# A change to a kernel

A Trainium2 kernel in Tile for eight cores. Each change is traced through the code before it is run; then its result is given, and at the end why.

## The inputs

From the reference program:

~~~python
kernel_name = 'mk_seq_postln_d1_jaxref_r8_92af12'
~~~

The reference program's inputs, by name, type and shape, before any split over the cores:

~~~text
L0_attn_x: bfloat16 [8, 1024, 128]
L0_attn_gamma: bfloat16 [128]
L0_attn_beta: bfloat16 [128]
L0_attn_f_in_w: bfloat16 [512, 128]
L0_attn_f_conv_w: bfloat16 [256, 1, 4]
L0_attn_f_conv_b: bfloat16 [256]
L0_attn_f_xproj_w: bfloat16 [40, 256]
L0_attn_f_dt_w: bfloat16 [256, 8]
L0_attn_f_dt_b: bfloat16 [256]
L0_attn_f_A_log: bfloat16 [256, 16]
L0_attn_f_D: bfloat16 [256]
L0_attn_f_out_w: bfloat16 [128, 256]
L0_attn_b_in_w: bfloat16 [512, 128]
L0_attn_b_conv_w: bfloat16 [256, 1, 4]
L0_attn_b_conv_b: bfloat16 [256]
L0_attn_b_xproj_w: bfloat16 [40, 256]
L0_attn_b_dt_w: bfloat16 [256, 8]
L0_attn_b_dt_b: bfloat16 [256]
L0_attn_b_A_log: bfloat16 [256, 16]
L0_attn_b_D: bfloat16 [256]
L0_attn_b_out_w: bfloat16 [128, 256]
L0_ffn_Wg: bfloat16 [128, 8]
L0_ffn_bg: bfloat16 [8]
L0_ffn_W0: bfloat16 [8, 128, 512]
L0_ffn_b0: bfloat16 [8, 512]
L0_ffn_W1: bfloat16 [8, 128, 512]
L0_ffn_b1: bfloat16 [8, 512]
L0_ffn_W2: bfloat16 [8, 512, 128]
L0_ffn_b2: bfloat16 [8, 128]
~~~

## The kernel

This version passes the check below. Parts that the changes do not touch are left out, as marked.

~~~python
import concourse.bass as bass
import concourse.tile as tile
from concourse import mybir
F32 = mybir.dt.float32
FR = mybir.dt.float32r
BF = mybir.dt.bfloat16
HF = mybir.dt.float16
ACT = mybir.ActivationFunctionType
ALU = mybir.AluOpType
AX = mybir.AxisListType
EPS = 1e-5
T = 1024
K = 512
def input_shard_spec():
    return {"L0_attn_x": (("core_a", "core_b", "hbm"), None, None)}
def kernel(tc, ins, outs):
# ... lines 17 to 19 left out
    dirs = ("f", "b")
    def P_(d, name):
        return ins["L0_attn_%s_%s" % (d, name)]
    with (
        tc.sbuf_pool(name="const", bufs=1) as cp,
        tc.tile_pool(name="dram", bufs=1, space=bass.MemoryType.DRAM) as dp,
    ):
        ps_ctx = tc.psum_pool(name="ps", bufs=1)
        pp = ps_ctx.__enter__()
        mm_ctx = tc.psum_pool(name="psm", bufs=1)
        cur = [mm_ctx.__enter__(), dict(tag="mm", bufs=2)]
        def mmt(shape, dtype, name):
            return cur[0].tile(shape, dtype, name=name, **cur[1])
        psq_ctx = tc.psum_pool(name="psq", bufs=1)
        pq = psq_ctx.__enter__()
        X = [cp.tile([128, 4, 128], BF, name="X%d" % q) for q in range(2)]
        xv = x[0].rearrange("(q p c) d -> q p c d", p=128, c=4)
        inw, cw, xpw, dtw, alog, outw, vec, rows = {}, {}, {}, {}, {}, {}, {}, {}
        vlist = {"f": [("gamma", ins["L0_attn_gamma"][:].rearrange("(h p) -> h p", h=1), 1),
                       ("beta", ins["L0_attn_beta"][:].rearrange("(h p) -> h p", h=1), 1)],
                 "b": [("b0", ins["L0_ffn_b0"][:].rearrange("e (c p) -> (e c) p", p=128), 32),
                       ("b1", ins["L0_ffn_b1"][:].rearrange("e (c p) -> (e c) p", p=128), 32)]}
        for d in dirs:
            for nm in ("conv_b", "dt_b", "D"):
                vlist[d].append((d + nm, P_(d, nm)[:].rearrange("(h p) -> h p", h=2), 2))
            NV = sum(n for _, _, n in vlist[d])
            vec[d] = cp.tile([NV, 128], BF, name="vec" + d)
# ... lines 47 to 50 left out
            inw[d] = cp.tile([128, 4, 128], BF, name="inw" + d)
            cw[d] = cp.tile([128, 2, 4], BF, name="cw" + d)
            xpw[d] = cp.tile([40, 256], BF, name="xpw" + d)
            dtw[d] = cp.tile([128, 2, 8], BF, name="dtw" + d)
            alog[d] = cp.tile([128, 2, 16], BF, name="alog" + d)
            outw[d] = cp.tile([128, 256], BF, name="outw" + d)
        Wg = cp.tile([128, 8], BF, name="Wg")
        bgB = cp.tile([128, 8], BF, name="bgB")
        b2 = cp.tile([8, 128], BF, name="b2")
        def ld(eng, what, d=None, part=0):
            if what == "X":
                eng.dma_start(out=X[d][:], in_=xv[d])
            elif what == "inw":
                eng.dma_start(out=inw[d][:], in_=P_(d, "in_w")[:, :].rearrange("(c p) k -> p c k", p=128))
            elif what == "cw":
                eng.dma_start(out=cw[d][:], in_=P_(d, "conv_w")[:, 0, :].rearrange("(h p) j -> p h j", p=128))
            elif what == "xpw":
                eng.dma_start(out=xpw[d][:], in_=P_(d, "xproj_w")[:, :])
            elif what == "dtw":
                eng.dma_start(out=dtw[d][:], in_=P_(d, "dt_w")[:, :].rearrange("(h p) r -> p h r", p=128))
            elif what == "alog":
                eng.dma_start(out=alog[d][:], in_=P_(d, "A_log")[:, :].rearrange("(h p) n -> p h n", p=128))
            elif what == "outw":
                eng.dma_start(out=outw[d][:], in_=P_(d, "out_w")[:, :])
            elif what == "vec":
                for nm, ap, n in (vlist[d][:2] if part == 0 else vlist[d][2:]):
                    r0 = rows[nm][1]
                    eng.dma_start(out=vec[d][r0:r0 + n, :], in_=ap)
        EN = mybir.EngineType
        ms = tc.manual_schedule(engines={EN.PE, EN.Activation, EN.DVE, EN.Pool})
        ms.__enter__()
# ... lines 82 to 97 stand in the diff
        ld(nc.sync, "vec", "b", 1)
        ld(nc.sync, "xpw", "b")
        ld(nc.sync, "dtw", "b")
        ld(nc.sync, "outw", "b")
        nc.sync.dma_start(out=Wg[:], in_=ins["L0_ffn_Wg"][:, :])
        nc.sync.dma_start(out=bgB[:], in_=ins["L0_ffn_bg"][:].unsqueeze(0).to_broadcast([128, 8]))
        nc.sync.dma_start(out=b2[:], in_=ins["L0_ffn_b2"][:, :])
        Wg32 = cp.tile([128, 8], F32, name="Wg32")
        W0 = cp.tile([128, 8, 512], BF, name="W0")
        W1 = cp.tile([128, 8, 512], BF, name="W1")
        W2 = cp.tile([128, 8, 4, 128], BF, name="W2")
        ones = cp.tile([128, 128], BF, name="ones")
# ... lines 110 to 115 stand in the diff
        warm = pq.tile([128, 512], F32, name="warm", tag="Q1")
        def heat(n):
            for _ in range(n):
                nc.tensor.matmul(warm[:, 0:128], lhsT=ones[:], rhs=ones[:], start=True, stop=True)
        heat(30)
        identr = cp.tile([128, 128], FR, name="identr")
        nc.vector.tensor_copy(out=identr[:], in_=ident[:])
        ident32 = cp.tile([128, 128], F32, name="ident32")
        nc.vector.tensor_copy(out=ident32[:], in_=ident[:])
        xhi = cp.tile([128, T + 6], HF, name="xhi")
        xlo = cp.tile([128, T + 6], HF, name="xlo")
        for t in (xhi, xlo):
            nc.gpsimd.memset(t[:, 0:3], 0.0)
            nc.gpsimd.memset(t[:, T + 3:T + 6], 0.0)
        r = cp.tile([128, 8, 128], F32, name="r")
        vecT, aneg, dgD, outwT, chi, clo, zwT, xpT, dtT, hst = {}, {}, {}, {}, {}, {}, {}, {}, {}, {}
        c_dram = {(d, q): dp.tile([16, K], F32, name="cd%s%d" % (d, q)) for d in dirs for q in range(2)}
        u32, sz, dt, duT, BT = {}, {}, {}, {}, {}
        def col(nm, i=0):
            d, r0 = rows[nm]
            return vecT[d][:, r0 + i:r0 + i + 1]
# ... lines 137 to 148 stand in the diff
            zwT[d] = wp.tile([128, 2, 128], BF, name="zwT", bufs=2)
            xpT[d] = wp.tile([128, 2, 96], F32, name="xpT", bufs=2)
            dtT[d] = wp.tile([8, 2, 128], FR, name="dtT", bufs=2)
            aneg[d] = cp.tile([128, 2, 16], F32, name="aneg" + d)
# ... lines 153 to 166 stand in the diff
        def w_clo(d, h):
            nc.vector.tensor_tensor(out=clo[d][:, h, :, :].rearrange("p a b -> p (a b)"), in0=psw[(d, h)][:],
                                    in1=chi[d][:, h, :, :].rearrange("p a b -> p (a b)"), op=ALU.subtract)
        def w_tr(d, wt):
            wts[d] = wt
            for h in range(2):
                nc.tensor.transpose(wt[:, h * 128:(h + 1) * 128], inw[d][:, 2 + h, :], ident[:])
            for h in range(2):
                nc.tensor.transpose(wt[:, 512 + h * 40:552 + h * 40], xpw[d][:, h * 128:(h + 1) * 128], ident[0:40, 0:40])
            for h in range(2):
                nc.tensor.transpose(wt[0:8, 640 + h * 128:768 + h * 128], dtw[d][:, h, :], ident[:])
        def w_ev(d):
            wt = wts[d]
            tx = wt[:, 512:592].rearrange("p (h a) -> p h a", h=2)
            nc.scalar.copy(out=xpT[d][:, :, 0:8], in_=tx[:, :, 0:8])
            nc.scalar.copy(out=xpT[d][:, :, 32:96].rearrange("p h (a b) -> p h a b", a=2)[:, :, :, 0:16],
                           in_=tx[:, :, 8:40].rearrange("p h (a b) -> p h a b", a=2))
            nc.scalar.copy(out=dtT[d][:].rearrange("p h k -> p (h k)"), in_=wt[0:8, 640:896])
            nc.scalar.copy(out=zwT[d][:].rearrange("p h k -> p (h k)"), in_=wt[:, 0:256])
# ... lines 186 to 194 stand in the diff
        def ln_stat(q):
            st = wp.tile([128, 4, 6], F32, name="st", bufs=2)
            mv = mv_[q] = wp.tile([128, 4, 2], F32, name="mv", bufs=2)
            for c in range(4):
                nc.vector.bn_stats(out=st[:, c, :], in_=X[q][:, c, :])
# ... lines 200 to 207 stand in the diff
                nc.vector.tensor_scalar(out=xh[:, c, :], in0=X[q][:, c, :], scalar1=mv_[q][:, c, 0:1], scalar2=lns[q][:, c:c + 1],
                                        op0=ALU.subtract, op1=ALU.mult)
        def ln_tp(q, tp):
# ... lines 211 to 243 stand in the diff
            dt[key] = wp.tile([128, 2, K], F32, name="dt", bufs=2)
            duT[key] = wp.tile([128, 4, 256], FR, name="duT", bufs=2)
            BT[key] = wp.tile([128, 4, 16], F32, name="BT", bufs=3)
        def s_conv(d, q, h, ps, part):
            k = 0
            for wt, xt in ((chi, xhi), (clo, xhi), (chi, xlo)):
                for j in range(4):
                    o = 3 + q * K + (j - 3 if d == "f" else 3 - j)
                    if k in part:
                        nc.tensor.matmul(ps[:], lhsT=wt[d][:, h, j, :], rhs=xt[:, o:o + K], start=(k == 0), stop=(k == 11))
# ... lines 254 to 270 stand in the diff
            nc.scalar.activation(out=dt[(d, q)][:, h, :], in_=ps[:], func=ACT.Softplus, bias=col(d + "dt_b", h))
        def s_pb(d, q, pb, bc):
            for c in range(4):
                nc.tensor.transpose(pb[:, c, :], bc[32:48, c * 128:(c + 1) * 128], ident32[32:48, 32:48])
        def s_du(d, q, h, du):
            nc.vector.tensor_mul(out=du[:, h, :], in0=dt[(d, q)][:, h, :], in1=u32[(d, q)][:, h, :])
        def s_pt(h, du, pt):
            for c in range(4):
                nc.tensor.matmul(pt[:, c, :], lhsT=du[:, h, c * 128:(c + 1) * 128], rhs=identr[:], start=True, stop=True)
        def stage(d, q):
            key = (d, q)
            s_alloc(d, q)
            pu = []
            for h in range(2):
# ... lines 285 to 329 stand in the diff
        def norm(wp, src, dst, n, tag, late):
            st = wp.tile([128, n, 6], F32, name="st" + tag, bufs=1)
            mv = wp.tile([128, n, 2], F32, name="mv" + tag, bufs=1)
            for c in range(n):
                nc.vector.bn_stats(out=st[:, c, :], in_=src[:, c, :])
                if c % 2:
                    yield
            for c in range(n):
                nc.vector.bn_aggr(out=mv[:, c, :], in_=st[:, c, :])
            rs = wp.tile([128, n], F32, name="rs" + tag, bufs=1)
            nc.vector.tensor_scalar_add(rs[:], mv[:, :, 1], EPS)
            nc.gpsimd.tensor_tensor(out=rs[:], in0=rs[:], in1=mhalf[:, 0:n], op=ALU.pow)
            for _ in range(4 if late else 1):
                yield
            for c in range(n):
                nc.vector.tensor_scalar(out=dst[:, c, :], in0=src[:, c, :], scalar1=mv[:, c, 0:1], scalar2=rs[:, c:c + 1],
                                        op0=ALU.subtract, op1=ALU.mult)
# ... lines 347 to 349 left out
        def gating(th, gp):
            def tg(t):
                return dict(bufs=1) if gp is cp else dict(tag=t, bufs=1 if t == "dg" else 2)
            c0 = th * 4
            x1 = gp.tile([128, 4, 128], F32, name="x1%d" % th, **tg("chi"))
            yield from norm(gp, r[:, c0:c0 + 4, :], x1, 4, "a%d" % th, th == 0)
            if th == 0:
                yield
            tp = mmt([128, 4, 128], F32, "tp1")
            for c in range(4):
                nc.tensor.transpose(tp[:, c, :], x1[:, c, :], ident32[:])
# ... lines 361 to 364 left out
            nc.scalar.copy(out=xT32[:], in_=tp[:])
            yield
            xT = xTs[th] = gp.tile([128, 4, 128], HF, name="xT%d" % th, **tg("clo"))
            nc.scalar.copy(out=xT[:], in_=tp[:])
# ... lines 369 to 371 left out
            lg = mmt([128, 4, 8], F32, "lg")
# ... lines 373 to 378 left out
            nc.vector.tensor_tensor(out=ls[:], in0=lg[:], in1=bgB[:].unsqueeze(1).to_broadcast([128, 4, 8]), op=ALU.add)
# ... lines 380 to 388 left out
            nc.vector.scalar_tensor_tensor(out=e1[:], in0=ls[:], scalar=2.0, in1=sm[:].to_broadcast([128, 4, 8]),
                                           op0=ALU.mult, op1=ALU.subtract)
# ... lines 391 to 396 left out
            nc.scalar.activation(out=e1[:], in_=e1[:], func=ACT.Tanh, scale=0.5)
# ... lines 398 to 400 left out
            nc.vector.scalar_tensor_tensor(out=e1[:], in0=e1[:], scalar=1.0, in1=rep[:], op0=ALU.add, op1=ALU.mult)
            wgt = wgts[th] = gp.tile([128, 4, 8], F32, name="wgt%d" % th, bufs=1)
            nc.vector.tensor_scalar_mul(wgt[:], e1[:], 0.5)
            wb = gp.tile([128, 4, 8], BF, name="wb%d" % th, bufs=1)
# ... lines 405 to 408 left out
            tw = mmt([8, 4, 128], BF, "tw")
            for c in range(4):
                nc.tensor.transpose(tw[:, c, :], wb[:, c, :], ident[:])
# ... lines 412 to 414 left out
            wT = gp.tile([8, 4, 128], BF, name="wT%d" % th, **tg("dtT"))
            nc.scalar.copy(out=wT[:], in_=tw[:])
            yield
            if th == 0:
                yield
            pb = mmt([128, 4, 128], F32, "pb")
            for c in range(4):
                nc.tensor.matmul(pb[:, c, :], lhsT=wT[:, c, :], rhs=b2[:], start=True, stop=True)
            yield
            if th == 0:
                yield
# ... lines 426 to 499 stand in the diff
            s_du("f", 0, h, du)
# ... lines 501 to 531 stand in the diff
        yps = {}
        mt = {}
        cnt = [0]
        def diag(i):
            ph, np_ = pairs[i]
            key = phases[ph][0:2]
            n = np_ * 2
            Dg = wp.tile([128, 4, 128, 2], FR, name="Dg", bufs=3)
            if i < 2 or np_ in ((1, 2, 4, 5, 6, 7) if ph < 3 else (1, 4, 6, 7)):
                for j in range(2):
                    nc.gpsimd.affine_select(out=Dg[:, :, :, j], in_=BT[key][:, :, n + j:n + j + 1].to_broadcast([128, 4, 128]),
                                            pattern=[[0, 4], [-1, 128]], compare_op=ALU.is_equal, fill=0.0, base=0, channel_multiplier=1)
            else:
                for c in range(4):
                    for j in range(2):
                        nc.scalar.activation(out=Dg[:, c, :, j], in_=ident[:], func=ACT.Copy, scale=BT[key][:, c, n + j:n + j + 1])
            return Dg
        def qmm(i, h, Dg):
            key = phases[pairs[i][0]][0:2]
            Q = pq.tile([128, K, 2], F32, name="Q%d" % h, tag="Q%d" % h)
            for c in range(4):
                nc.tensor.matmul(Q[:, c * 128:(c + 1) * 128, :].rearrange("p t j -> p (t j)"), lhsT=duT[key][:, c, h * 128:(h + 1) * 128],
                                 rhs=Dg[:, c, :, :].rearrange("p t j -> p (t j)"), start=True, stop=True)
            return Q
        def ymm(i, j):
            ph, np_ = pairs[i]
            key = phases[ph][0:2]
            jobs = [(0, j), (1, j)]
            if np_ == 0:
                jobs = [(0, 0)] if j == 0 else [(1, 0), (0, 1), (1, 1)]
                if j == 0:
                    yps[ph] = [pp.tile([128, K], F32, name="y%d" % h, tag="y%d" % h) for h in range(2)]
                nc.tensor.matmul(yps[ph][j][:], lhsT=dgD[key[0]][:, j, :], rhs=u32[key][:, j, :], start=True, stop=False)
            for h, jj in jobs:
                nc.tensor.matmul(yps[ph][h][:], lhsT=identr[:], rhs=mt[(i, jj)][:, h, :], start=False, stop=(np_ == 7 and jj == 1))
# ... lines 567 to 569 left out
        def finish_y(ph):
            key = phases[ph][0:2]
            yg = ygs[ph] = wp.tile([128, 2, K], F32, name="yg", bufs=1)
            for h in range(2):
                nc.vector.tensor_tensor(out=yg[:, h, :], in0=yps[ph][h][:], in1=sz[key][:, h, :], op=ALU.mult)
        def finish_o(ph):
            d, q = phases[ph][0:2]
            po = pos[ph] = mmt([128, 4, 128], F32, "po")
            ygv = ygs[ph][:].rearrange("k h (p c) -> k h c p", c=4)
            for c in range(4):
                for h in range(2):
                    nc.tensor.matmul(po[:, c, :], lhsT=ygv[:, h, c, :], rhs=outwT[d][:, h, :], start=(h == 0), stop=(h == 1))
        def finish_r(ph):
            d, q = phases[ph][0:2]
            done.add(ph)
            nc.vector.tensor_tensor(out=r[:, q * 4:q * 4 + 4, :], in0=pos[ph][:], in1=r[:, q * 4:q * 4 + 4, :], op=ALU.add)
        As = {}
        def exps(i, h):
            ph, np_ = pairs[i]
            d, q = key = phases[ph][0:2]
            for j in range(2):
                n = np_ * 2 + j
                a = As[(i, h, j)] = wp.tile([128, K], F32, name="a", bufs=8)
                nc.scalar.activation(out=a[:], in_=dt[key][:, h, :], func=ACT.Exp, scale=aneg[d][:, h, n:n + 1])
        Cbs = {}
        def cload(g):
            ph, np_ = pairs[g * 2]
            key = phases[ph][0:2]
            Cbs[g] = wp.tile([128, 4, K], F32, name="Cb", bufs=2)
            nc.sync.dma_start(out=Cbs[g][:], in_=c_dram[key][np_ * 2:np_ * 2 + 4, :].unsqueeze(0).to_broadcast([128, 4, K]))
# ... lines 600 to 612 stand in the diff
        NPRE = 6
        PRE = {(NP - 2, 1): (0,), (NP - 1, 0): (1,), (NP - 1, 1): (2, 3), (NP, 0): (4,), (NP, 1): (5,)}
        pres = {}
        PUMPS = {(NP - 5, 0): 3, (NP - 5, 1): 2, (NP - 4, 0): 3, (NP - 3, 0): 3, (NP - 2, 0): 2}
        def up(k, ps, w):
            th, e, c, sl = chunks[k]
            nc.tensor.matmul(ps[:, sl], lhsT=w[:, e, c * 128:(c + 1) * 128], rhs=xTs[th][:].rearrange("p c k -> p (c k)")[:, sl],
                             start=True, stop=True)
        def pre(k):
            e, c = k // 4, k % 4
            if k % 2 == 0:
                pres[k // 2] = wp.tile([128, 2, 2, 512], HF, name="pre", **(dict(tag="sz", bufs=3), dict(tag="sz", bufs=3), dict(tag="u32", bufs=2),
                                       dict(tag="dt", bufs=2), dict(tag="duT", bufs=2), dict(tag="du", bufs=1))[k // 2])
            t = pres[k // 2]
            pg, ph = mmt([128, 512], F32, "pg"), mmt([128, 512], F32, "ph")
            up(k, pg, W1)
            up(k, ph, W0)
            nc.scalar.activation(out=t[:, k % 2, 0, :], in_=pg[:], func=ACT.Silu, bias=col("b1", e * 4 + c))
            nc.scalar.activation(out=t[:, k % 2, 1, :], in_=ph[:], func=ACT.Identity, bias=col("b0", e * 4 + c))
        cload(0)
        Dgs = {0: diag(0)}
        hq = []
        exps(0, 0)
        exps(0, 1)
# ... lines 637 to 647 stand in the diff
            for h in range(2):
                if i < NP:
                    Q = qmm(i, h, Dgs[i])
                    for j in range(2):
                        n = np_ * 2 + j
                        a = As[(i, h, j)]
                        init = 0.0 if first else hst[d][:, n, h:h + 1]
                        H = Hs[j]
                        if d == "f":
                            nc.vector.tensor_tensor_scan(out=H[:, h, :], data0=a[:], data1=Q[:, :, j], initial=init, op0=ALU.mult, op1=ALU.add)
                        else:
                            nc.vector.tensor_tensor_scan(out=H[:, h, ::-1], data0=a[:, ::-1], data1=Q[:, ::-1, j], initial=init, op0=ALU.mult, op1=ALU.add)
                if LAG <= i < NP + LAG:
# ... lines 661 to 668 stand in the diff
                    finish_r(2)
                if h == 0:
                    for hd, n, H in hq:
                        e = K - 1 if hd == "f" else 0
                        nc.scalar.copy(out=hst[hd][:, n, :], in_=H[:, :, e])
                    hq.clear()
                if i == NP - 1:
                    for j in range(2):
                        if h == 0:
                            mt[(i, j)] = wp.tile([128, 2, K], FR, name="m", bufs=5)
                        (nc.vector if h == 1 else nc.gpsimd).tensor_tensor(
# ... lines 680 to 685 stand in the diff
                            n = np_ * 2 + j
                            H = Hs[j]
                            if first:
                                hq.append((d, n, H))
                            m = wp.tile([128, 2, K], FR, name="m", bufs=5)
                            eng = nc.vector if cnt[0] % 16 == 15 else nc.gpsimd
# ... lines 692 to 707 stand in the diff
        for th in (1,):
# ... lines 709 to 716 stand in the diff
        G = {}
        hgs, pys = {}, {}
        NCH = 60
        def updown(k):
            G[k] = [pg_.tile([128, 512], F32, name="pg", bufs=2),
                    mmt([128, 512], F32, "ph") if k % 3 == 2 else pg_.tile([128, 512], F32, name="ph", bufs=2)]
            up(k, G[k][0], W1)
            up(k, G[k][1], W0)
        def glu(k):
            th, e, c, sl = chunks[k]
# ... lines 727 to 729 left out
            if k < NPRE:
                t = pres[k // 2]
                nc.vector.tensor_tensor(out=hg[:, c, :], in0=t[:, k % 2, 1, :], in1=t[:, k % 2, 0, :], op=ALU.mult)
                return
            sg = wp.tile([128, 512], HF, name="sg", tag="a", bufs=8)
            nc.scalar.activation(out=sg[:, sl], in_=G[k][0][:, sl], func=ACT.Silu, bias=col("b1", e * 4 + c))
            if c == 1 and k < 64 or (c == 0 and (e == 3 and th or 44 <= k < 48 or k >= NCH)):
                hb = wp.tile([128, 512], HF, name="hb", tag="m", bufs=5)
                nc.scalar.activation(out=hb[:, sl], in_=G[k][1][:, sl], func=ACT.Identity, bias=col("b0", e * 4 + c))
                nc.gpsimd.tensor_tensor(out=hg[:, c, sl], in0=hb[:, sl], in1=sg[:, sl], op=ALU.mult)
            else:
                nc.vector.scalar_tensor_tensor(out=hg[:, c, sl], in0=G[k][1][:, sl], scalar=col("b0", e * 4 + c), in1=sg[:, sl],
                                               op0=ALU.add, op1=ALU.mult)
        def proj(k):
            th, e, t = chunks[k][0:3]
            if t == 0:
                pys[(th, e)] = pp.tile([128, 4, 128], F32, name="py", tag="y%d" % (e % 2))
# ... lines 747 to 749 left out
        def combine(k):
            th, e = chunks[k][0:2]
            ty = wp.tile([128, 4, 128], F32, name="ty", tag="Dg", bufs=3)
            nc.vector.tensor_tensor(out=ty[:], in0=pys[(th, e)][:], in1=wgts[th][:, :, e:e + 1].to_broadcast([128, 4, 128]), op=ALU.mult)
            (nc.vector if e == 7 else nc.gpsimd).tensor_tensor(out=accs[th][:], in0=accs[th][:], in1=ty[:], op=ALU.add)
        def finish1():
            yield from norm(wp, accs[1][:], mine[1], 4, "b1", True)
            with tc.collective(replica_groups=[list(range(8))], shared_outs=[every[1][:]], sems=1) as cc:
                (recv,) = cc.sems
                cc.remote_dma_broadcast_einops(every[1][:], mine[1][:], remote_sem=recv, repeat="R p c k -> S p R c k")
                for _ in range(8):
# ... lines 761 to 768 left out
        while NPRE + slot < NCH:
            k = NPRE + slot
            if slot == 1:
                finish_o(3)
            if slot == 3:
                finish_r(3)
                side.append(gating(0, wp))
            while ready < NCH and all(ready + j in gdone for j in range(4)):
# ... lines 777 to 785 left out
            for _ in range(2 if ready - pj > 4 else 1):
# ... lines 787 to 791 left out
            if k == 42:
                side.append(finish1())
            if side and next(side[0], 0) == 0:
# ... lines 795 to 814 left out
        def last_stats(h):
            st = wp.tile([128, 2, 6], F32, name="stl%d" % h, bufs=1)
            mv = mvl[h] = wp.tile([128, 2, 2], F32, name="mvl%d" % h, bufs=1)
# ... lines 818 to 863 left out
~~~

## The check

Each version is built for the chip and then run in the instruction-level simulator with its race detector on. The run must end, and the outputs must be finite and agree with the reference within bounds. A version can fail by a data race, a semaphore race, a deadlock, NaN or inf, wrong values, a read of memory that it has not written, or a refusal by the build. The simulator fills memory that was never written with NaN and refuses most reads of bytes that still belong to an earlier tile. Tile gives a tile its slot at its first write; tiles of one tag take their slots in the order in which the code first writes them, while other ready work may be reordered; a deadlock over slots is found when the kernel is built.

## Change 1, to the kernel above

~~~diff
--- before.py
+++ after.py
@@ -82,16 +82,16 @@
         sp = tc.manual_schedule()
         sp.__enter__()
         ld(nc.sync, "X", 0)
-        ld(nc.scalar, "inw", "f")
-        ld(nc.sync, "cw", "f")
+        ld(nc.scalar, "cw", "f")
+        ld(nc.sync, "inw", "f")
         ld(nc.scalar, "vec", "f", 0)
         ld(nc.sync, "vec", "f", 1)
+        ld(nc.sync, "cw", "b")
+        ld(nc.sync, "inw", "b")
         ld(nc.sync, "X", 1)
         ld(nc.scalar, "xpw", "f")
         ld(nc.scalar, "dtw", "f")
-        ld(nc.scalar, "alog", "f")
-        ld(nc.sync, "inw", "b")
-        ld(nc.sync, "cw", "b")
+        ld(nc.sync, "alog", "f")
         ld(nc.sync, "alog", "b")
         ld(nc.sync, "outw", "f")
         ld(nc.sync, "vec", "b", 0)
@@ -110,6 +110,10 @@
         nc.vector.memset(ones[:], 1.0)
         mhalf = cp.tile([128, 8], F32, name="mhalf")
         nc.vector.memset(mhalf[:], -0.5)
+        epsb = cp.tile([128, 1], F32, name="epsb")
+        nc.vector.memset(epsb[:], EPS)
+        scr = cp.tile([128, 1], F32, name="scr")
+        nc.scalar.activation(out=scr[:], in_=epsb[:], func=ACT.Sqrt)
         ident = cp.tile([128, 128], BF, name="ident")
         nc.gpsimd.affine_select(out=ident[:], in_=ones[:], pattern=[[-1, 128]], compare_op=ALU.is_equal,
                                 fill=0.0, base=0, channel_multiplier=1)
@@ -137,12 +141,13 @@
         scan_ctx = tc.sbuf_pool(name="scan", bufs=2)
         wp = scan_ctx.__enter__()
         psw, wts = {}, {}
-        def w_vec(d):
+        def w_vec(d, vps):
             n = vec[d].shape[0]
-            vps = pq.tile([128, n], BF, name="vps", tag="Q0") if d == "f" else pp.tile([128, n], BF, name="vps", tag="y0")
-            nc.tensor.transpose(vps[:], vec[d][:], ident[0:n, 0:n])
+            nc.tensor.transpose(vps[:, 0:n], vec[d][:], ident[0:n, 0:n])
+        def w_vev(d, vps):
+            n = vec[d].shape[0]
             vecT[d] = cp.tile([128, n], F32, name="vecT" + d)
-            nc.vector.tensor_copy(out=vecT[d][:], in_=vps[:])
+            nc.vector.tensor_copy(out=vecT[d][:], in_=vps[:, 0:n])
         def w_alloc(d):
             chi[d] = wp.tile([128, 2, 4, 128], HF, name="chi", bufs=2)
             clo[d] = wp.tile([128, 2, 4, 128], BF, name="clo", bufs=2)
@@ -153,14 +158,13 @@
             dgD[d] = cp.tile([128, 2, 128], F32, name="dgD" + d)
             outwT[d] = cp.tile([128, 2, 128], F32, name="owT" + d)
             hst[d] = cp.tile([128, 16, 2], F32, name="hst" + d)
-            nc.gpsimd.memset(xpT[d][:], 0.0)
         dgs = {}
         def w_dg(d, h):
             dg = dgs[(d, h)] = wp.tile([128, 4, 128], BF, name="dg", tag="a", bufs=8)
-            nc.vector.tensor_tensor(out=dg[:], in0=ident[:].unsqueeze(1).to_broadcast([128, 4, 128]),
-                                    in1=cw[d][:, h, :].unsqueeze(2).to_broadcast([128, 4, 128]), op=ALU.mult)
-        def w_psw(d, h):
-            ps = psw[(d, h)] = pp.tile([128, 512], F32, name="psw", tag="y%d" % h)
+            nc.gpsimd.affine_select(out=dg[:], in_=cw[d][:, h, :].unsqueeze(2).to_broadcast([128, 4, 128]), pattern=[[0, 4], [-1, 128]],
+                                    compare_op=ALU.is_equal, fill=0.0, base=0, channel_multiplier=1)
+        def w_psw(d, h, ps):
+            psw[(d, h)] = ps
             nc.tensor.matmul(ps[:], lhsT=inw[d][:, h, :], rhs=dgs[(d, h)][:].rearrange("p a b -> p (a b)"), start=True, stop=True)
         def w_chi(d, h):
             nc.scalar.copy(out=chi[d][:, h, :, :].rearrange("p a b -> p (a b)"), in_=psw[(d, h)][:])
@@ -186,9 +190,9 @@
         def w_out(d, wo):
             for h in range(2):
                 nc.tensor.transpose(wo[:, h * 128:(h + 1) * 128], outw[d][:, h * 128:(h + 1) * 128], ident[:])
-            nc.scalar.copy(out=outwT[d][:].rearrange("p h k -> p (h k)"), in_=wo[:])
+        def w_oev(d, wo):
+            nc.scalar.copy(out=outwT[d][:].rearrange("p h k -> p (h k)"), in_=wo)
         def w_misc(d):
-            nc.vector.tensor_scalar_mul(aneg[d][:], aneg[d][:], -1.0)
             for h in range(2):
                 nc.vector.tensor_scalar_mul(dgD[d][:, h, :], ident32[:], col(d + "D", h))
         lns, mv_, xh_, tp_ = {}, {}, {}, {}
@@ -200,8 +204,11 @@
             for c in range(4):
                 nc.vector.bn_aggr(out=mv[:, c, :], in_=st[:, c, :])
             rstd = lns[q] = wp.tile([128, 4], F32, name="rstd", bufs=2)
-            nc.vector.tensor_scalar_add(rstd[:], mv[:, :, 1], EPS)
-            nc.gpsimd.tensor_tensor(out=rstd[:], in0=rstd[:], in1=mhalf[:, 0:4], op=ALU.pow)
+            if q == 0:
+                nc.scalar.activation(out=rstd[:], in_=mv[:, :, 1], func=ACT.Sqrt, bias=epsb[:])
+            else:
+                nc.vector.tensor_scalar_add(rstd[:], mv[:, :, 1], EPS)
+                nc.gpsimd.tensor_tensor(out=rstd[:], in0=rstd[:], in1=mhalf[:, 0:4], op=ALU.pow)
         def ln_xh(q):
             xh = xh_[q] = wp.tile([128, 4, 128], F32, name="xh", bufs=1)
             for c in range(4):
@@ -211,33 +218,49 @@
             tp_[q] = tp
             for c in range(4):
                 nc.tensor.transpose(tp[:, c, :], xh_[q][:, c, :], ident32[:])
-        def ln_ev(q):
+        x32s = {}
+        def ln_ev(q, part):
             sl = slice(3 + q * K, 3 + q * K + K)
+            if part == 0:
+                nc.scalar.activation(out=xhi[:, sl].rearrange("k (p c) -> k c p", c=4), in_=tp_[q][:], func=ACT.Identity,
+                                     scale=col("gamma"), bias=col("beta"))
+                return
             x32 = wp.tile([128, K], F32, name="x32", bufs=1)
-            nc.scalar.activation(out=xhi[:, sl].rearrange("k (p c) -> k c p", c=4), in_=tp_[q][:], func=ACT.Identity,
-                                 scale=col("gamma"), bias=col("beta"))
             nc.vector.tensor_scalar(out=x32[:].rearrange("k (p c) -> k c p", c=4), in0=tp_[q][:],
                                     scalar1=col("gamma"), scalar2=col("beta"), op0=ALU.mult, op1=ALU.add)
             nc.vector.tensor_sub(out=xlo[:, sl], in0=x32[:], in1=xhi[:, sl])
+        def res2(q):
             nc.gpsimd.tensor_scalar_mul(r[:, q * 4:q * 4 + 4, :], X[q][:], 2.0)
         pend = []
-        def zproj(d, q, late=True):
+        have = dict(c=0, b=0, d=0)
+        def z_mm(d, q, h, ps):
+            for k, xt in enumerate((xhi, xlo)):
+                nc.tensor.matmul(ps[:], lhsT=zwT[d][:, h, :], rhs=xt[:, 3 + q * K:3 + q * K + K], start=(k == 0), stop=(k == 1))
+        def zproj(d, q):
             sz[(d, q)] = wp.tile([128, 2, K], F32, name="sz", bufs=3)
-            pz = []
-            for h in range(2):
-                ps2 = mmt([128, 512], F32, "psz") if late else pq.tile([128, 512], F32, name="psz", tag="Q%d" % h)
-                pz.append(ps2)
-                for k, xt in enumerate((xhi, xlo)):
-                    nc.tensor.matmul(ps2[:], lhsT=zwT[d][:, h, :], rhs=xt[:, 3 + q * K:3 + q * K + K], start=(k == 0), stop=(k == 1))
-            yield
-            for h in range(2):
-                if late:
-                    nc.scalar.copy(out=sz[(d, q)][:, h, :], in_=pz[h][:])
-                else:
-                    nc.scalar.activation(out=sz[(d, q)][:, h, :], in_=pz[h][:], func=ACT.Silu)
-            if late:
-                pend.append(sz[(d, q)])
-            yield
+            pz = [mmt([128, 512], F32, "psz") for _ in range(2)]
+            for h in range(2):
+                z_mm(d, q, h, pz[h])
+            yield 2
+            for h in range(2):
+                nc.scalar.copy(out=sz[(d, q)][:, h, :], in_=pz[h][:])
+            pend.append(sz[(d, q)])
+        def prep_b():
+            vps = mmt([128, 128], BF, "vps")
+            w_vec("b", vps)
+            wt = mmt([128, 896], BF, "wt")
+            w_tr("b", wt)
+            yield 2
+            w_vev("b", vps)
+            w_ev("b")
+            yield 0
+            wo = mmt([128, 2, 256], BF, "wo")
+            for k, d in enumerate(dirs):
+                w_out(d, wo[:, k, :])
+            yield 1
+            for k, d in enumerate(dirs):
+                w_oev(d, wo[:, k, :])
+            w_misc("b")
         def s_alloc(d, q):
             key = (d, q)
             u32[key] = wp.tile([128, 2, K], F32, name="u32", bufs=2)
@@ -254,17 +277,14 @@
                     k += 1
         def s_u(d, q, h, ps):
             nc.scalar.activation(out=u32[(d, q)][:, h, :], in_=ps[:], func=ACT.Silu, bias=col(d + "conv_b", h))
-        def s_psx(d, q, ps):
-            for h in range(2):
+        def s_psx(d, q, ps, hs=(0, 1)):
+            for h in hs:
                 nc.tensor.matmul(ps[:], lhsT=xpT[d][:, h, :], rhs=u32[(d, q)][:, h, :], start=(h == 0), stop=(h == 1))
-        def s_xev(d, q, ps, e):
+        def s_xev(d, q, ps, cpy):
             xr = wp.tile([8, K], FR, name="xr", tag="xh", bufs=1)
             bc = wp.tile([96, K], F32, name="bc", tag="x32", bufs=1)
-            for o, i in ((xr[:], ps[0:8, :]), (bc[:], ps[:])):
-                if e == "act":
-                    nc.scalar.copy(out=o, in_=i)
-                else:
-                    nc.vector.tensor_copy(out=o, in_=i)
+            cpy(out=xr[:], in_=ps[0:8, :])
+            nc.scalar.copy(out=bc[:], in_=ps[:])
             nc.sync.dma_start(out=c_dram[(d, q)][:], in_=bc[64:80, :])
             return xr, bc
         def s_dt(d, q, h, ps):
@@ -285,45 +305,49 @@
                 ps = mmt([128, 512], F32, "psu")
                 pu.append(ps)
                 s_conv(d, q, h, ps, range(0, 6))
-                yield
+                yield 1 + h
                 s_conv(d, q, h, ps, range(6, 12))
-                yield
+                yield 1 + h
             for h in range(2):
                 s_u(d, q, h, pu[h])
             while pend:
                 t = pend.pop()
                 nc.scalar.activation(out=t[:], in_=t[:], func=ACT.Silu)
-            yield
+            yield 0
             ps = mmt([96, K], F32, "psx")
-            s_psx(d, q, ps)
-            yield
-            xr, bc = s_xev(d, q, ps, "act")
-            yield
+            for hs in (((0,), (1,)) if (d, q) == ("f", 1) else ((0, 1),)):
+                s_psx(d, q, ps, hs)
+                yield 1
+            xr, bc = s_xev(d, q, ps, nc.scalar.copy)
+            have["c"] += 1
+            yield 0
             pd = []
             for h in range(2):
                 ps2 = mmt([128, K], F32, "psd")
                 pd.append(ps2)
                 nc.tensor.matmul(ps2[:], lhsT=dtT[d][:, h, :], rhs=xr[:], start=True, stop=True)
-            yield
+            yield 2
             for h in range(2):
                 s_dt(d, q, h, pd[h])
-            yield
+            yield 0
             pb = mmt([128, 4, 16], F32, "pb")
             s_pb(d, q, pb, bc)
             du = wp.tile([128, 2, K], FR, name="du", bufs=1)
             for h in range(2):
                 s_du(d, q, h, du)
             nc.vector.tensor_copy(out=BT[key][:], in_=pb[:])
-            yield
+            have["b"] += 1
+            yield 0
             pts = []
             for h in range(2):
                 pt = mmt([128, 4, 128], F32, "pt")
                 pts.append(pt)
                 s_pt(h, du, pt)
-            yield
+            yield 2
             for h in range(2):
                 nc.scalar.copy(out=duT[key][:, :, h * 128:(h + 1) * 128], in_=pts[h][:])
-            yield
+            have["d"] += 1
+            yield 0
         def run(g):
             for _ in g:
                 pass
@@ -426,74 +450,74 @@
             acc = accs[th] = gp.tile([128, 4, 128], F32, name="acc%d" % th, **tg("chi"))
             nc.vector.tensor_tensor(out=acc[:], in0=pb[:], in1=x1[:], op=ALU.add)
             yield
-        scr = wp.tile([128, 1], F32, name="scr", bufs=1)
-        ln_stat(0)
         w_alloc("f")
         w_alloc("b")
-        w_dg("f", 0)
-        w_dg("f", 1)
-        w_psw("f", 0)
-        w_psw("f", 1)
+        for h in range(2):
+            w_dg("f", h)
+        nc.gpsimd.memset(xpT["f"][:], 0.0)
+        for h in range(2):
+            w_dg("b", h)
+        nc.gpsimd.memset(xpT["b"][:], 0.0)
+        res2(0)
+        ln_stat(0)
+        pswf = [pp.tile([128, 512], F32, name="psw", tag="y%d" % h) for h in range(2)]
+        for h in range(2):
+            w_psw("f", h, pswf[h])
+        vps = pq.tile([128, 128], BF, name="vps", tag="Q0")
+        w_vec("f", vps)
+        w_vev("f", vps)
         w_chi("f", 0)
-        w_chi("f", 1)
+        nc.vector.reciprocal(out=lns[0][:], in_=lns[0][:])
         ln_xh(0)
-        w_vec("f")
         heat(6)
         ln_tp(0, mmt([128, 4, 128], F32, "tp"))
-        w_tr("f", pq.tile([128, 896], BF, name="wt", tag="Q0"))
         w_clo("f", 0)
+        ln_ev(0, 0)
+        w_chi("f", 1)
+        ln_ev(0, 1)
         w_clo("f", 1)
-        ln_ev(0)
-        w_ev("f")
-        heat(4)
-        for d in dirs:
-            nc.scalar.activation(out=aneg[d][:], in_=alog[d][:], func=ACT.Exp)
+        pswb = pq.tile([128, 2, 512], F32, name="pswb", tag="Q1")
+        for h in range(2):
+            w_psw("b", h, pswb[:, h, :])
         key = ("f", 0)
         s_alloc("f", 0)
         pu = [mmt([128, 512], F32, "psu"), mmt([128, 512], F32, "psu")]
         s_conv("f", 0, 0, pu[0], range(12))
-        ln_stat(1)
-        w_dg("b", 0)
-        w_dg("b", 1)
-        ln_xh(1)
-        w_psw("b", 0)
-        w_psw("b", 1)
-        tq = pq.tile([128, 2, 4, 128], F32, name="tq", tag="Q1")
-        ln_tp(1, tq[:, 0, :, :])
-        s_u("f", 0, 0, pu[0])
-        ln_ev(1)
+        w_tr("f", pq.tile([128, 896], BF, name="wt", tag="Q0"))
         w_chi("b", 0)
         w_chi("b", 1)
+        w_ev("f")
         s_conv("f", 0, 1, pu[1], range(12))
+        ln_stat(1)
+        s_u("f", 0, 0, pu[0])
+        w_clo("b", 0)
+        w_clo("b", 1)
+        res2(1)
+        ln_xh(1)
+        w_misc("f")
         s_u("f", 0, 1, pu[1])
         nc.scalar.activation(out=scr[:], in_=ident32[:, 0:1], func=ACT.Softplus)
-        w_clo("b", 0)
-        w_clo("b", 1)
-        w_misc("f")
         psx = mmt([96, K], F32, "psx")
         s_psx("f", 0, psx)
-        xr, bc = s_xev("f", 0, psx, "dve")
+        tq = pq.tile([128, 4, 128], F32, name="tq", tag="Q0")
+        ln_tp(1, tq)
+        xr, bc = s_xev("f", 0, psx, nc.vector.tensor_copy)
+        ln_ev(1, 0)
+        ln_ev(1, 1)
         sz[key] = wp.tile([128, 2, K], F32, name="sz", bufs=3)
         pz = [pp.tile([128, K], F32, name="pz", tag="y%d" % h) for h in range(2)]
-        pd = [pq.tile([128, K], F32, name="pd", tag="Q%d" % h) for h in range(2)]
-        for k, xt in enumerate((xhi, xlo)):
-            nc.tensor.matmul(pz[0][:], lhsT=zwT["f"][:, 0, :], rhs=xt[:, 3:3 + K], start=(k == 0), stop=(k == 1))
+        z_mm("f", 0, 0, pz[0])
+        pd = pq.tile([128, 2, K], F32, name="pd", tag="Q1")
         for h in range(2):
-            nc.tensor.matmul(pd[h][:], lhsT=dtT["f"][:, h, :], rhs=xr[:], start=True, stop=True)
-            s_dt("f", 0, h, pd[h][:])
-        nc.scalar.activation(out=scr[:], in_=ident32[:, 0:1], func=ACT.Exp)
+            nc.tensor.matmul(pd[:, h, :], lhsT=dtT["f"][:, h, :], rhs=xr[:], start=True, stop=True)
+            s_dt("f", 0, h, pd[:, h, :])
         pb = mmt([128, 4, 16], F32, "pb")
         s_pb("f", 0, pb, bc)
-        for k, xt in enumerate((xhi, xlo)):
-            nc.tensor.matmul(pz[1][:], lhsT=zwT["f"][:, 1, :], rhs=xt[:, 3:3 + K], start=(k == 0), stop=(k == 1))
+        z_mm("f", 0, 1, pz[1])
+        for d in dirs:
+            nc.scalar.activation(out=aneg[d][:], in_=alog[d][:], func=ACT.Exp)
+            nc.scalar.activation(out=aneg[d][:], in_=aneg[d][:], func=ACT.Copy, scale=-1.0)
         nc.vector.tensor_copy(out=BT[key][:], in_=pb[:])
-        nc.vector.tensor_copy(out=sz[key][:, 0, :], in_=pz[0][:])
-        pend.append(sz[key])
-        w_vec("b")
-        w_tr("b", pq.tile([128, 896], BF, name="wt", tag="Q1"))
-        w_ev("b")
-        w_out("f", pp.tile([128, 256], BF, name="wo", tag="y0"))
-        w_out("b", pp.tile([128, 256], BF, name="wo", tag="y0"))
         du = wp.tile([128, 2, K], FR, name="du", bufs=1)
         pts = []
         for h in range(2):
@@ -501,31 +525,26 @@
             pt = mmt([128, 4, 128], F32, "pt")
             pts.append(pt)
             s_pt(h, du, pt)
+        nc.vector.tensor_copy(out=sz[key][:, 0, :], in_=pz[0][:])
         for h in range(2):
             nc.vector.tensor_copy(out=duT[key][:, :, h * 128:(h + 1) * 128], in_=pts[h][:])
-        nc.vector.tensor_copy(out=sz[key][:, 1, :], in_=pz[1][:])
-        w_misc("b")
         def background():
             yield from stage("f", 1)
-            yield 1
+            yield from prep_b()
             yield from zproj("f", 1)
             yield from stage("b", 1)
-            yield 2
             yield from zproj("b", 1)
             yield from zproj("b", 0)
             yield from stage("b", 0)
-            yield 3
             nc.sync.dma_start(out=W1[:], in_=ins["L0_ffn_W1"][:, :, :].rearrange("e p h -> p e h"))
-            yield
             nc.sync.dma_start(out=W0[:], in_=ins["L0_ffn_W0"][:, :, :].rearrange("e p h -> p e h"))
             yield
             nc.sync.dma_start(out=W2[:], in_=ins["L0_ffn_W2"][:, :, :].rearrange("e (c p) k -> p e c k", p=128))
-            yield
             nc.scalar.copy(out=Wg32[:], in_=Wg[:])
+            yield
             while 2 not in done:
                 yield
             yield from gating(1, cp)
-            yield 4
         phases = [("f", 0, True), ("f", 1, False), ("b", 1, True), ("b", 0, False)]
         pairs = [(ph, np_) for ph in range(4) for np_ in range(8)]
         state = {}
@@ -600,13 +619,14 @@
         LAG = 2
         NP = len(pairs)
         gen = background()
-        marks = [0]
-        quota = 0.0
+        live = [0]
+        fin = []
         def pump(n):
             for _ in range(n):
-                v = next(gen, None)
-                if v is not None:
-                    marks[0] = v
+                live[0] = next(gen, 0) or 0
+        def need(what, ph):
+            while have[what] < ph:
+                pump(1)
         halves = (slice(0, 256), slice(256, 512))
         chunks = [(th, e, c, slice(0, 512)) for th in (1, 0) for e in range(8 if th else 7) for c in range(4)]
         chunks += [(0, 7, c, hs) for hs in halves for c in range(4)]
@@ -637,11 +657,10 @@
         Dgs[1] = diag(1)
         def step(i):
             if i < NP and i % 2 == 0 and i // 2 + 1 < NP // 2:
-                need = pairs[i + 2][0]
-                while marks[0] < need:
-                    pump(1)
+                need("c", pairs[i + 2][0])
                 cload(i // 2 + 1)
             if i < NP:
+                need("d", pairs[i][0])
                 ph, np_ = pairs[i]
                 d, q, first = phases[ph]
                 Hs = [wp.tile([128, 2, K], F32, name="H", bufs=6) for j in range(2)]
@@ -661,8 +680,15 @@
                     ymm(i - LAG, h)
                 if i + 1 < NP:
                     exps(i + 1, h)
+                held = False
+                if fin and fin[0][0] == "r":
+                    finish_r(fin.pop(0)[1])
                 if h == 0 and i in (LAG + 9, LAG + 17):
-                    finish_o(pairs[i - LAG - 2][0])
+                    fin.append(("o", (i - LAG) // 8 - 1))
+                if fin and live[0] < 2:
+                    finish_o(fin[0][1])
+                    fin[0] = ("r", fin[0][1])
+                    held = True
                 if h == 1 and i == LAG + 24:
                     finish_o(2)
                 if h == 0 and i == LAG + 25:
@@ -680,6 +706,7 @@
                             out=mt[(i, j)][:, h, :], in0=Hs[j][:, h, :], in1=Cbs[i // 2][:, (np_ * 2 + j) % 4, :], op=ALU.mult)
                 if h == 1:
                     if i + 2 < NP:
+                        need("b", pairs[i + 2][0])
                         Dgs[i + 2] = diag(i + 2)
                     if i < NP - 1:
                         for j in range(2):
@@ -692,16 +719,17 @@
                             cnt[0] += 1
                             eng.tensor_tensor(out=m[:], in0=H[:], in1=Cbs[i // 2][:, n % 4, :].unsqueeze(1).to_broadcast([128, 2, K]), op=ALU.mult)
                             mt[(i, j)] = m
-                    if i in (LAG + 9, LAG + 17):
-                        finish_r(pairs[i - LAG - 2][0])
                     if LAG <= i < NP + LAG and pairs[i - LAG][1] == 7:
                         finish_y(pairs[i - LAG][0])
-                if i < NP and i not in (LAG + 9, LAG + 17) and not (h == 1 and i in (LAG + 8, LAG + 16)):
+                if i < NP and not held:
                     pump(0 if (i, h) >= (NP - 2, 1) else PUMPS.get((i, h), 1))
                 for k in PRE.get((i, h), ()):
                     pre(k)
         for i in range(NP + 2):
             step(i)
+            if i == 0:
+                nc.vector.tensor_copy(out=sz[key][:, 1, :], in_=pz[1][:])
+                pend.append(sz[key])
         pump(100)
         sp.__exit__(None, None, None)
         every, mine = {}, {}
@@ -709,8 +737,6 @@
             every[th] = wp.tile([128, 8, 4, 128], BF, name="every%d" % th, tag="Cb")
             mine[th] = wp.tile([128, 4, 128], BF, name="mine%d" % th, tag="dtT", bufs=2)
         ov = out[:, :, :].rearrange("r (q p c) d -> q p r c d", p=128, c=4)
-        epsb = wp.tile([128, 1], F32, name="epsb", bufs=1)
-        nc.vector.memset(epsb[:], EPS)
         psq_ctx.__exit__(None, None, None)
         psg_ctx = tc.psum_pool(name="psg", bufs=1)
         pg_ = psg_ctx.__enter__()
~~~

### Trace

1. Diff in order.
 - Loads move between the sync and scalar queues. `epsb` and `scr` move into `cp`, with an early Sqrt.
 - `w_vec`, `w_out` and `w_psw` take PSUM tiles from the caller. `w_dg` moves to Pool, and the `aneg` negation moves to ScalarE.
 - `rstd` for q=0 becomes Sqrt plus reciprocal. `ln_ev` splits in two, and `res2` splits off.
 - `zproj` has one yield. `prep_b` is new, on tag "mm". Yields carry a live count, and `have` counts stages.
 - The prologue is reordered, with `pswb` new on Q1, `tq` moved to Q0 and `pd` made one tile on Q1.
 - `need` replaces `marks`; `fin` and `held` replace the direct `finish_o` and `finish_r` calls of phases 0 and 1 and the fixed pump skips. The `pz[1]` copy moves behind `step(0)`.

2. PSUM size. Tags y0 and y1 take 2 banks, "mm" takes 2, and Q0 and Q1 take 4 (`[128, K, 2]` F32 is 4 KiB each), so 8. `pswb` and `pd` are 2·512·4 = 4096 B and each `h` is one bank. `wt` is 1792 B and `wo` is 1024 B. All fit, and each matmul stays in one bank.

3. New operands.
 - `w_dg` keeps elements where p − k = 0, the same form as `diag`; both operands are in SBUF, so Pool may run it.
 - Sqrt takes a `[128,1]` bias `epsb`, written by the memset just before the first Sqrt. `reciprocal(out=lns[0]...)` makes 1/sqrt(var+eps). The Trainium skill measures Sqrt at 58 ULP at most on [1,2), which is small here. Reading and writing `lns[0]` in place spans two engines and is tracked by Tile.
 - `aneg` = −exp(alog), by Exp then Copy with scale −1.0; the removed DVE multiply is thus replaced.

4. Q1 chain: `warm`, `pswb`, `pd`, then Q1. The last `heat(6)` precedes `w_psw("b", ...)`, and `heat(4)` is deleted. `w_chi` and `w_clo` for "b" precede `pd`; `s_dt` precedes `qmm`. Q0 chain: `vps` (read by `w_vev`), `wt` (read by `w_ev`), `tq` (read by both parts of `ln_ev(1, ...)`), then Q0. Each reader stands before the next writer.

5. y chain: `pswf`, `pz`, `yps`. Is `pz[1]` still unread when `yps` is written? `yps` first appears in `ymm(0, 0)` at step 2, and the copy `in_=pz[1][:]` stands after step 0. `key` at kernel scope is still `("f", 0)`. The copy also precedes the Silu of `pend`: pump calls 1–4 are convolutions (steps 0 and 1), and call 5, with `while pend`, falls in step 2.

6. "mm" in the prologue, two slots: tp, psu0, psu1, psx, pb, pt0, pt1. psu1 reuses tp, whose readers `ln_ev(0, 0)` and `ln_ev(0, 1)` come earlier. psx needs psu0 (`s_u`), pb needs psu1, pt0 needs psx (`s_xev`), and pt1 needs pb (the BT copy). All are earlier in the code.

7. Tags "xh" and "x32" have one slot each.
 - "xh": `xh(0)`, `xh(1)`, `xr`. `ln_tp(1, tq)` reads `xh(1)` before `s_xev` writes `xr`.
 - "x32": x32 of q=0, then `bc` in `s_xev`, then x32 of q=1 in `ln_ev(1, 1)`. `bc` is still to be read by `s_pb("f", 0, pb, bc)`, which stands later in the code. Can this close a cycle?
 - The DVE write of x32(1) waits for `bc`'s release, which needs `s_pb` on PE and the `c_dram` DMA. PE work ahead of `s_pb` is `z_mm` for h=0 and the two `pd` matmuls. `z_mm` reads xhi/xlo columns 3..514, while `ln_ev(1, 1)` writes from column 515. `pd` needs `xr`, written on DVE before x32(1), and `pswb`'s slot, freed by the earlier `w_clo`. `pb` needs psu1's slot, freed by `s_u` on ScalarE.
 - ScalarE's `bc` copy and `ln_ev(1, 0)` need only `psx` and `tq`; the `s_dt` copies behind them need only `pd`.
 - Nothing before `s_pb` waits for the DVE write, so per-engine order has no cycle; DVE merely stalls. A builder that demanded one total order would differ, but the statement lets other ready work proceed.

8. Background calls.
 - Stage f1 takes calls 1–13, since psx is split; c comes at call 8, b at 11, d at 13. `prep_b` yields at 14–16. Call 17 does `w_oev` and `w_misc("b")`, then `zproj("f", 1)`. Stage b1 is calls 18–29. Call 30 starts z(b,1), call 31 z(b,0), and calls 32–43 are stage b0.
 - Two calls per step put c=1 in step 3 (needed at 6), d=1 by step 6 (needed at 8), c=2 at call 24 near step 12 (needed at 14), d=2 near step 14 (needed at 16), and c=3 at call 38 near step 19 (needed at 22). `need` would pump anyway.

9. Slots along that run. `sz` has 3: z(b,0) is copied at call 32, about step 16, and reuses f0's slot, read by `finish_y(0)` at step 9. `u32` (b,1) at call 22, near step 11, needs (f,0), last read by `ymm` at step 2. `dt` (b,1) at call 26 needs exps up to step 6. `duT` (b,1) at call 29 needs `qmm` of step 7. All are closed by earlier code.

10. `fin` and "mm". At (11, 0) 22 calls have run and the last yield is 0, so `finish_o(0)` runs, `held` stops the pump, and `finish_r(0)` runs a half-step later. At (19, 0), with one call lost, call 37 yielded 1 (psx live), so `po` takes the second slot; `finish_r(1)` comes before call 38, and psd opens at call 39. Indices: (11−2)//8−1 = 0 and (19−2)//8−1 = 1. `outwT["f"]` is written at call 17, before step 11. `finish_o(2)` at step 26 meets an idle background.

11. Names read early: `vecT["b"]` is first read in stage b1 or `w_misc("b")`, after `w_vev("b", vps)` in call 15. `zwT["b"]`, `dtT["b"]` and `xpT["b"]` come from `w_ev("b")`, also call 15. The xpT memsets stand before `w_ev`. `res2(1)` precedes any `finish_r`. Gating starts after `done` holds 2 at step 27, as the unchanged `PUMPS` expect.

12. Weighing: no certain fault was found. The riskiest new access is x32 of q=1 taking the slot of `bc` ahead of `s_pb`; it closes because `s_pb` and the PE work before it never wait on that write. A pass is forecast, with a slot deadlock as the remaining risk.

Verdict before the run: it passes the check (chance of passing: 75 in 100).

### Result

The version passed the check.

## Why change 1 passed

A near version deadlocked:

~~~text
concourse.bass_interp.DeadlockException: Deadlock detected!
Tile Cb_1458 (needed by I-1459, InstDMACopy from kernel.py::618) is waiting for a slot of tag 'Cb' (without tag= or offset=, a tile's tag is its name) of pool 'scan' (bufs=2); all of that tag's slots are held by Cb_1244, Cb_1362.
Tile po_1426 (needed by I-1427, InstMatmult from kernel.py::600) is waiting for a slot of tag 'mm' of pool 'psm' (bufs=2); all of that tag's slots are held by psu_1296, psu_1355.
If the tiles on a line above must be live at the same time, raise bufs= for their tag or give some of them another tag.
[cut]
~~~

From that version to this one (the hunks that bear on the fault; 5 others are left out):

~~~diff
--- before.py
+++ after.py
@@ -306,7 +306,7 @@
                 pu.append(ps)
                 s_conv(d, q, h, ps, range(0, 6))
-                yield
+                yield 1 + h
                 s_conv(d, q, h, ps, range(6, 12))
-                yield
+                yield 1 + h
             for h in range(2):
                 s_u(d, q, h, pu[h])
@@ -314,12 +314,12 @@
                 t = pend.pop()
                 nc.scalar.activation(out=t[:], in_=t[:], func=ACT.Silu)
-            yield
+            yield 0
             ps = mmt([96, K], F32, "psx")
             for hs in (((0,), (1,)) if (d, q) == ("f", 1) else ((0, 1),)):
                 s_psx(d, q, ps, hs)
-                yield
+                yield 1
             xr, bc = s_xev(d, q, ps, nc.scalar.copy)
             have["c"] += 1
-            yield
+            yield 0
             pd = []
             for h in range(2):
@@ -620,7 +620,9 @@
         NP = len(pairs)
         gen = background()
+        live = [0]
+        fin = []
         def pump(n):
             for _ in range(n):
-                next(gen, None)
+                live[0] = next(gen, 0) or 0
         def need(what, ph):
             while have[what] < ph:
@@ -679,6 +681,13 @@
                 if i + 1 < NP:
                     exps(i + 1, h)
+                held = False
+                if fin and fin[0][0] == "r":
+                    finish_r(fin.pop(0)[1])
                 if h == 0 and i in (LAG + 9, LAG + 17):
-                    finish_o(pairs[i - LAG - 2][0])
+                    fin.append(("o", (i - LAG) // 8 - 1))
+                if fin and live[0] < 2:
+                    finish_o(fin[0][1])
+                    fin[0] = ("r", fin[0][1])
+                    held = True
                 if h == 1 and i == LAG + 24:
                     finish_o(2)
@@ -711,9 +720,7 @@
                             eng.tensor_tensor(out=m[:], in0=H[:], in1=Cbs[i // 2][:, n % 4, :].unsqueeze(1).to_broadcast([128, 2, K]), op=ALU.mult)
                             mt[(i, j)] = m
-                    if i in (LAG + 9, LAG + 17):
-                        finish_r(pairs[i - LAG - 2][0])
                     if LAG <= i < NP + LAG and pairs[i - LAG][1] == 7:
                         finish_y(pairs[i - LAG][0])
-                if i < NP and i not in (LAG + 9, LAG + 17) and not (h == 1 and i in (LAG + 8, LAG + 16)):
+                if i < NP and not held:
                     pump(0 if (i, h) >= (NP - 2, 1) else PUMPS.get((i, h), 1))
                 for k in PRE.get((i, h), ()):
~~~

The tightest place is `po`, which needs one of the two "mm" slots while the background stage holds some. At half-step (11, 0) this version has made 22 pump calls. Call 22 ran `s_u`, the reader of both `psu` tiles, and ended at `yield 0`, so `finish_o(0)` finds free slots. At (19, 0) call 37 has left only `psx` live (`yield 1`). `if fin and live[0] < 2:` admits `po`, and `finish_r` is placed before call 38.

The near version skipped the pump at (10, 1), so only 21 calls preceded (11, 0). Call 21 leaves two `psu` tiles written and unread, and `finish_o` was unconditional. `s_u` then stood in call 22, at (12, 0), behind `po` and behind the `cload` of step 12. The message agrees: `po_1426` waits while `psu_1296` and `psu_1355` hold the tag.

`Cb_1458` is likely that `cload`. Its slot is freed by step 11's products, which need `qmm(11, 1)`, queued behind `po` on PE. The printed lines do not show what kept `s_u` from running ahead on ScalarE.

The rule, from the code's two-slot tag and the message: with both "mm" slots held, a new "mm" tile deadlocks if the last readers of both slots wait, directly or not, for work behind it, so place it after a slot's last reader or raise `bufs`.

On a chip. No chip run of this version is shown, and a pass in the simulator leaves that open.

The trace in hindsight. Step 10 decided it: its 22 and 37 calls, with live counts 0 and 1, recount correctly. In both cases the gate lets `finish_o` through at once, so its delaying branch is not exercised there.

Step 7 is false in "need only `psx` and `tq`": the `bc` copy also needs the x32 slot, freed by the `tensor_sub` of `ln_ev(0, 1)`. Its PE list before `s_pb` also omits `ln_tp(1, tq)`. Neither closes a cycle.

Step 9's "near step 11" is loose rather than false: call 22 falls at (10, 1), the last pump before step 11. Step 1 is false for `w_out`: its line `def w_out(d, wo):` is unchanged, and only its copy moved, to `w_oev`. Step 7 also calls the work of `s_dt` copies; the code runs Softplus activations there.

The pass settles the doubt about x32 of q=1 waiting on `bc`. The trace ranked that risk highest, while the near version broke at `po`.

To carry over. When a generator shares a two-slot PSUM tag with code outside it, count its calls up to each outside allocation. Check which tiles are still unread at that yield.
